# A change to a kernel

A Trainium2 kernel in raw Bass. Each change is traced through the code before it is run; then its result is given, and at the end why.

## The inputs

From the reference program:

~~~python
kernel_name = 'mk_hybrid_d1_jaxref_r4_ea9ce1'
~~~

The reference program's inputs, by name, type and shape:

~~~text
L0_attn_a_x: float32 [4, 1024, 512]
L0_attn_a_in_proj_w: float32 [2192, 512]
L0_attn_a_conv_w: float32 [1152, 4]
L0_attn_a_conv_b: float32 [1152]
L0_attn_a_dt_bias: float32 [16]
L0_attn_a_A_log: float32 [16]
L0_attn_a_D: float32 [16]
L0_attn_a_norm_w: float32 [1024]
L0_attn_a_out_proj_w: float32 [512, 1024]
L0_attn_b_in_proj_w: float32 [512, 2368]
L0_attn_b_conv_w: float32 [1280, 4]
L0_attn_b_conv_b: float32 [1280]
L0_attn_b_A_log: float32 [64]
L0_attn_b_D: float32 [64]
L0_attn_b_dt_bias: float32 [64]
L0_attn_b_norm_w: float32 [1024]
L0_attn_b_out_proj_w: float32 [1024, 512]
L0_ffn_in_gamma: float32 [512]
L0_ffn_in_beta: float32 [512]
L0_ffn_agg_w: float32 [512, 512]
L0_ffn_agg_b: float32 [512]
L0_ffn_pn_gamma: float32 [512]
L0_ffn_pn_beta: float32 [512]
L0_ffn_d1_w: float32 [512, 2048]
L0_ffn_d1_b: float32 [2048]
L0_ffn_d2_w: float32 [2048, 512]
L0_ffn_d2_b: float32 [512]
L0_ffn_bc_w: float32 [512, 512]
L0_ffn_bc_b: float32 [512]
L0_ffn_gate_w: float32 [512, 512]
L0_ffn_gate_b: float32 [512]
L0_ffn_out_gamma: float32 [512]
L0_ffn_out_beta: float32 [512]
~~~

## The kernel

This version passes the check below. Parts that the changes do not touch are left out, as marked.

~~~python
from contextlib import ExitStack
import concourse.bass as bass
from concourse import mybir
F32 = mybir.dt.float32
F32R = mybir.dt.float32r
BF16 = mybir.dt.bfloat16
ALU = mybir.AluOpType
ACT = mybir.ActivationFunctionType
P = 128
DM = 512
KD = DM // P
E = 1024
KE = E // P
BATCH, SEQ = 4, 1024
TOK = BATCH * SEQ
SUP = 256
NSUP = TOK // SUP
SUP_PER_BATCH = SEQ // SUP
TAPS = 4
HALO = TAPS - 1
LN_EPS = 1e-5
FLOOR = -104.0
# ... lines 23 to 28 stand in the diff
    def __call__(self, name):
        if name not in self.named:
            self.named[name] = self.program.enter_context(self.nc.semaphore(f"{self.tag}_{name}"))
        return self.named[name]
    def clear(self, eng):
        for s in self.named.values():
            eng.sem_clear(s)
def keep_running(nc, bank, ident, count):
    for _ in range(count):
        nc.tensor.matmul(bank[:, 0:P], ident[:], ident[:], start=True, stop=True)
class Steps:
    def __init__(self):
        self.base, self.n = 0, 0
    def next(self):
        self.n += 1
# ... lines 44 to 60 left out
def newton_rsqrt_column(nc, link, r, v, tmp):
    link(nc.vector.tensor_scalar(tmp, r, r, v, ALU.mult, ALU.mult))
    link(nc.vector.tensor_scalar(tmp, tmp, -0.5, 1.5, ALU.mult, ALU.add))
# ... lines 64 to 69 left out
def arenas(nc, ctx):
    words = {"w": KD * (2 * E + 2 * P + 64), "cv": 10 * SUP, "pre": 10 * (HALO + SUP), "z": KE * SUP, "x": 4 * DM}
# ... lines 72 to 78 left out
def mixer_inputs(arena, cfg):
    return cut(arena["x"], 0, 2, DM), cut(arena["w"], 0, KD, cfg.proj)
def ffn_inputs(arena):
    return {"d1": cut(arena["w"], 0, KD, 2048), "agg": cut(arena["cv"], 0, KD, DM), "gate": cut(arena["pre"], 0, KD, DM),
            "x_in": [cut(arena["z"], 0, 4, DM), cut(arena["x"], 0, 4, DM)],
# ... lines 84 to 98 left out
def load_in(sp, x_in, w_in, xs_src, w, x_loaded, xbc_loaded):
    sp.dma_start(x_in[:], xs_src[0]).then_inc(x_loaded, 16)
# ... lines 101 to 107 left out
class FirstNorm:
    def __init__(self, nc, c, arena, cfg, signals):
        self.nc, self.norm, self.root = nc, c["norm"], c["root"]
        self.x_in, self.xn = mixer_inputs(arena, cfg)[0], cut(arena["x"], 2 * DM, 2, DM)
        self.x_loaded, self.var_ready, self.r0_ready, self.xn_ready = (
            signals(k) for k in ("x_loaded", "var_ready", "r0_ready", "xn_ready"))
    def on_vector(self, dve, link):
        stats, mv, ln_v, ln_r = (self.norm[k] for k in ("stats", "mv", "ln_v", "ln_r"))
        dve.wait_ge(self.x_loaded, 16)
        self.nc.vector.bn_stats(stats[:, 0, :], self.x_in[:, 0, :])
        link(self.nc.vector.bn_stats(stats[:, 1, :], self.x_in[:, 1, :]))
        self.nc.vector.bn_aggr(mv[:, 0, :], stats[:, 0, :])
        link(self.nc.vector.bn_aggr(mv[:, 1, :], stats[:, 1, :]))
        self.nc.vector.tensor_scalar(ln_v[:], mv[:, :, 1], LN_EPS, None, ALU.add).then_inc(self.var_ready, 1)
        dve.wait_ge(self.r0_ready, 1)
        for j in range(2):
            self.nc.vector.tensor_scalar(self.xn[:, j, :], self.x_in[:, j, :], mv[:, j, 0:1], ln_r[:, j:j + 1],
# ... lines 125 to 129 left out
class FirstGroup:
    def __init__(self, nc, c, arena, signals):
        self.nc, self.norm = nc, c["ffn_norm"]
        self.x_in = ffn_inputs(arena)["x_in"][0]
        self.x_loaded, self.stats_ready, self.scale_chain, self.shift_ready, self.x1_ready = (
            signals(k) for k in ("x_loaded0", "stats_ready", "scale_chain", "shift_ready", "x1_ready"))
    def on_vector(self, dve, link):
        stats, mv = self.norm["stats"], self.norm["mv"]
        dve.wait_ge(self.x_loaded, 16)
        for t in range(4):
            ins = self.nc.vector.bn_stats(stats[:, t, :], self.x_in[:, t, :])
# ... lines 141 to 144 left out
    def on_gpsimd(self, pool):
# ... lines 146 to 148 left out
        self.nc.gpsimd.tensor_scalar(v_in[:], mv[:, :, 1], LN_EPS, None, ALU.add).then_inc(self.scale_chain, 1)
# ... lines 150 to 153 left out
    def on_scalar(self, act):
        shift, r_in = self.norm["shift"], self.norm["r_in"]
        act.wait_ge(self.shift_ready, 1)
        for t in range(4):
            self.nc.scalar.activation(self.x_in[:, t, :], self.x_in[:, t, :], ACT.Identity, bias=shift[:, t:t + 1],
                                      scale=r_in[:, t:t + 1]).then_inc(self.x1_ready, 1)
def build_constants(nc, ctx, ffn_w, mixers, weights, arena, mixer_signals, x_src, warm_bank):
    def sb(name, shape, dt=F32):
        return ctx.enter_context(nc.sbuf_tensor(name, shape, dt))
    c = {}
    c["ident"] = sb("ident", [P, P])
    c["tri_le"] = sb("tri_le", [P, P])
    c["tri_gt"] = sb("tri_gt", [P, P])
    c["ones"] = sb("ones", [P, P])
    c["mean_w"] = sb("mean_w", [P, P])
    c["root"] = sb("root", [P, 2])
    c["norm"] = {k: sb(k, shape) for k, shape in (("stats", [P, 2, 6]), ("mv", [P, 2, 2]), ("ln_v", [P, 2]), ("ln_r", [P, 2]))}
    c["ffn_norm"] = {k: sb(f"ffn_{k}", shape) for k, shape in (
# ... lines 172 to 177 stand in the diff
    c["keep"] = sb("keep", [P, NSUP + 1])
    c["quad_row"] = sb("quad_row", [P, 1])
    hd = sb("hd", [P, 2, 4, 16])
    low = sb("low", [P, 8, 8])
    lrow = sb("lrow", [P, 16, 4])
    c["ffn"] = {k: sb(k, [P, KD]) for k in ("in_gamma", "in_beta", "agg_b", "pn_gamma", "pn_beta", "d2_b", "gate_b", "bc_b")}
    c["ffn"]["d1_b"] = sb("d1_b", [P, 16])
    c["ffn_loaded"], c["ffn_count"] = ctx.enter_context(nc.semaphore("ffn_loaded")), 16 * 12
    c["ffn_w"] = ffn_w
    c["weights"] = weights
    c["vectors"] = {m.tag: vectors(sb, m) for m in mixers}
    c["vectors_loaded"] = {m.tag: ctx.enter_context(nc.semaphore(f"vectors_loaded_{m.tag}")) for m in mixers}
    c["norm_loaded"] = {m.tag: ctx.enter_context(nc.semaphore(f"norm_loaded_{m.tag}")) for m in mixers}
    made, built = (ctx.enter_context(nc.semaphore(n)) for n in ("const_made", "const_built"))
    first_norm = FirstNorm(nc, c, arena, mixers[0], mixer_signals)
    with nc.Block() as block:
        @block.sync
        def _(sp):
            w = weights[mixers[0].tag]
            x_in, w_in = mixer_inputs(arena, mixers[0])
            load_in(sp, x_in, w_in, by_supertile(x_src), w, mixer_signals("x_loaded"), mixer_signals("xbc_loaded"))
# ... lines 199 to 205 left out
        def _(pool):
# ... lines 207 to 211 left out
            for t, v in (("ident", 0.0), ("tri_le", 1.0), ("tri_gt", 1.0), ("ones", 1.0), ("mean_w", 1.0 / DM),
# ... lines 213 to 240 left out
        def _(dve):
            dve.wait_ge(made, c["steps"])
            nc.vector.tensor_reduce(c["of_head"][:], hd[:].rearrange("p o e c -> p (o e) c"), mybir.AxisListType.X, ALU.add).then_inc(built, 1)
            nc.vector.tensor_reduce(c["low_row"][:], low[:].rearrange("p a b -> p (a b)"), mybir.AxisListType.X, ALU.add
                                    ).then_inc(built, 1)
            nc.vector.tensor_reduce(c["l_row"][:], lrow[:].rearrange("p a b -> p (a b)"), mybir.AxisListType.X, ALU.add
                                    ).then_inc(built, 1)
            nc.vector.tensor_reduce(c["quad_row"][:], c["ident"][:].rearrange("p (q e) -> p e q", e=32)[:, 0:1, :],
                                    mybir.AxisListType.X, ALU.add).then_inc(built, 1)
            dve.wait_ge(built, 4)
            nc.vector.tensor_scalar(c["sign_row"][:], c["low_row"][:], -2.0, 1.0, ALU.mult, ALU.add).then_inc(built, 1)
            nc.vector.tensor_scalar(c["s_row"][:], c["l_row"][:], -1.0, 1.0, ALU.mult, ALU.add).then_inc(built, 1)
# ... lines 253 to 260 left out
def mixer_phase(nc, sig, before, cfg, c, arena, later, psum, x_src, x_dst, w):
# ... lines 262 to 264 left out
    FOLD = 2 * N == P
    PADDED = HP < 32
    DECAYS, NP = 4, NS // 2
    GCOL = 2 * N if FOLD else 0
    ident, tri_le, tri_gt, ones = c["ident"], c["tri_le"], c["tri_gt"], c["ones"]
    xs_src = x_src.rearrange("(s j p) d -> s p j d", p=P, j=2)
    tile_src, tile_dst = (x.rearrange("(t p) d -> t p d", p=P) for x in (x_src, x_dst))
    ctx = ExitStack()
    with ctx:
        def sb(name, shape, dt=F32):
            return ctx.enter_context(nc.sbuf_tensor(f"{cfg.tag}_{name}", shape, dt))
        x_in, w_in = mixer_inputs(arena, cfg)
        w_out = sb("w_out", [P, KE, DM])
        conv_w, conv_b, norm_w, dt_bias, a_log, d_skip = (c["vectors"][cfg.tag][k] for k in (
            "conv_w", "conv_b", "norm_w", "dt_bias", "A_log", "D"))
# ... lines 280 to 286 stand in the diff
        pre = cut(arena["pre"], 0, NB, HALO + SUP)
        cv = cut(arena["cv"], 0, NB, SUP)
        xs = sb("xs", [P, KE, SUP])
        bcs = sb("bcs", [P, 2, SUP])
        z_raw = cut(arena["z"], 0, KE, SUP)
        zs = sb("zs", [P, KE, SUP])
        raw, sp_e = sb("raw", [P, 2, H]), sb("sp_e", [P, 2, H])
        dt = sb("dt", [P, 2, H])
        a_step = sb("a_step", [P, 2, H])
        aa = sb("aa", [P, ND, 2, NS, 4, 8])
        xt = sb("xt", [P, 2, E])
        bt = sb("bt", [P, 2, N])
        xdt = sb("xdt", [P, 2, H // 2, 48]) if PADDED else sb("xdt", [P, 2, H, HP])
        cs3 = sb("cs3", [P, 3, 2, H])
        e3 = sb("e3", [P, 3, 2, H])
        gt = sb("gt", [P, 2, P])
        hi = sb("hi", [P, NSET, P], F32R)
        parts, l_side = sb("parts", [P, NSET, P]), sb("l_side", [P, NSET, P])
        decay = sb("decay", [P, DECAYS, 8, P])
        y1 = sb("y1", [P, E])
        skip = sb("skip", [P, E])
        xw = sb("xw", [P, E])
        state = sb("state", [P, E // 2]) if FOLD else sb("state", [P, E])
        e_fold = sb("e_fold", [P, 2, H // 2]) if FOLD else None
        yz = sb("yz", [P, KE, P])
        sq = sb("sq", [P, KE, P])
        rs = sb("rs", [P, P])
        rv, rr, rt = sb("rv", [P, 1]), sb("rr", [P, 1]), sb("rt", [P, 1])
        kcol = sb("kcol", [P, 1])
# ... lines 316 to 321 stand in the diff
        setup_a = sig("setup_a")
        x_loaded = sig("x_loaded")
        res_loaded = [sig("res_loaded0"), sig("res_loaded1")]
        stored = [sig("stored0"), sig("stored1")]
        v_chain = sig("v_chain")
        a_chain = sig("a_chain")
        var_ready = sig("var_ready")
        r0_ready = sig("r0_ready")
        xn_ready = sig("xn_ready")
        work_full = sig("work_full")
        xnT_ready = sig("xnT_ready")
        raw_ready = sig("raw_ready")
        nabs_ready = sig("nabs_ready")
        sp_ready = sig("sp_ready")
# ... lines 336 to 439 left out
        class Section:
            def __init__(self, uses, base, parity, i, n, ln, before):
                self.uses, self.base, self.parity = uses, base, parity
                self.i, self.n, self.ln, self.before = i, n, ln, before
# ... lines 444 to 449 left out
        LAST = LOOP + (NSUP - 2) * len(loop_uses)
# ... lines 451 to 457 left out
        def last_but_one():
            sec = body(NSUP - 3)
            sec.ln = None
            return sec
        def last():
            return Section(last_uses, LAST, LOOP % 2, NSUP - 1, None, None, (loop_uses[-2:], NSUP - 2, NSUP - 1))
        def epilogue():
            return Section(epi_steps, LAST + len(last_uses), (LOOP + len(last_uses)) % 2, NSUP, None, None,
                           (last_uses[-2:], NSUP - 1, None))
# ... lines 467 to 502 left out
        with nc.Block() as block:
            @block.sync
            def _(sp):
                for s in stored:
                    sp.sem_inc(s, STORED)
                if later:
                    load_z(sp, w_in, w, sig("z_loaded"))
                sp.dma_start(w_out[:], w["out_proj"].rearrange("(k p) n -> p k n", p=P)).then_inc(out_loaded, 16)
                def load_x(m):
                    sp.wait_ge(xn_ready, FREE + 2 * m)
                    sp.dma_start(x_in[:], xs_src[m]).then_inc(x_loaded, 16)
                def load_res(i, j):
                    sp.wait_ge(stored[j], STORED + 16 * i)
                    sp.dma_start(x_res[:, j, :], tile_src[2 * i + j]).then_inc(res_loaded[j], 16)
                def store(i, j):
                    sp.wait_ge(out_done, FREE + 2 * i + j + 1)
                    sp.dma_start(tile_dst[2 * i + j], x_res[:, j, :]).then_inc(stored[j], 16)
# ... lines 520 to 528 left out
                def load_next_phase():
                    to, fw = ffn_inputs(arena), c["ffn_w"]
                    sp.wait_ge(silu_done, FREE + 3 * NSUP)
                    sp.wait_ge(halo_done, FREE + NSUP)
                    sp.dma_start(to["agg"], fw["agg_w"].rearrange("(k p) n -> p k n", p=P)).then_inc(before("w_agg"), 16)
                    sp.dma_start(to["gate"], fw["gate_w"].rearrange("(k p) n -> p k n", p=P)).then_inc(before("w_gate"), 16)
                    sp.wait_ge(work_full, last().full("zzb"))
                    sp.dma_start(to["d1"], fw["d1_w"].rearrange("(k p) n -> p k n", p=P)).then_inc(before("w_d1"), 16)
                    sp.wait_ge(zs_done, NSUP)
                    for t in stored:
                        sp.wait_ge(t, STORED + 16 * 2)
                    sp.dma_start(to["x_in"][0], by_group(x_dst)[0]).then_inc(before("x_loaded0"), 16)
                    for t in stored:
                        sp.wait_ge(t, STORED + 16 * 4)
                    sp.dma_start(to["x_in"][1], by_group(x_dst)[1]).then_inc(before("x_loaded1"), 16)
                    sp.wait_ge(stored[1], STORED + 16 * (SUP_PER_BATCH * (BATCH - 1)))
                    sp.dma_start(c["last"][0:BATCH - 1], x_dst.rearrange("(b s) d -> b s d", b=BATCH)[0:BATCH - 1, SEQ - 1, :]
                                 ).then_inc(before("last_loaded"), 16)
                load_x(1)
                load_res(0, 0)
                with nc.allow_non_contiguous_dma(reason="small vectors"):
                    load_norm(sp, c["vectors"][cfg.tag], w, c["norm_loaded"][cfg.tag])
                if later:
                    with nc.allow_non_contiguous_dma(reason="small vectors"):
# ... lines 553 to 558 stand in the diff
                    step(r + 1, r + 3, r, r + 2)
                step(NSUP - 2, None, NSUP - 3, NSUP - 1)
                load_next_phase()
                step(NSUP - 1, None, NSUP - 2, None)
# ... lines 563 to 570 stand in the diff
                    for k in range(KD):
                        mm = nc.tensor.matmul(dst, w_in[:, k, col:col + m], xnT[:, k, :],
                                              start=(k == 0), stop=(k == KD - 1))
                    return mm
                def b_times_c(bank):
                    for j in range(2):
                        mm = nc.tensor.matmul(bank[:, GCOL + j * P:GCOL + (j + 1) * P], bcs[0:N, 0, j * P:(j + 1) * P],
                                              bcs[0:N, 1, j * P:(j + 1) * P], start=True, stop=True)
                    return mm
                def use(name, sec):
                    i, n = sec.i, sec.n
                    idx = sec.uses.index(name)
                    if idx >= 2:
                        freed(pe, sec.uses[idx - 2], i, n)
                    elif sec.before:
                        names, bi, bn = sec.before
# ... lines 587 to 603 left out
                    elif name[0] == "z":
                        for place, b in enumerate(Z_BLOCKS[name]):
# ... lines 606 to 613 left out
                    elif name == "sums":
                        pe.wait_ge(aa_ready, n + 1)
                        for k, tri in enumerate((tri_le, tri_gt, ones)):
# ... lines 617 to 752 left out
                pe.sem_inc(ydiag_done, FREE + 2)
# ... lines 754 to 759 left out
                with pe.Fori(0, NSUP - 3) as r:
# ... lines 761 to 764 left out
                pe.wait_ge(exp_done, FREE + 2 * NSUP * NS)
                keep_running(nc, seg[0], ident, 10)
            @block.scalar
            def _(act):
# ... lines 769 to 985 left out
                        sums_exp(sec.n)
                        silus(sec)
                for s in (xnT_ready, tap_ready, z_ready, silu_done, xt_ready, bt_ready, seg_taken, exp_done, sq_done,
                          e3_ready):
                    act.sem_inc(s, FREE)
                sec = prologue()
                xnT_copy(sec, 0)
                xnT_copy(sec, 1)
                if not later:
                    nc.scalar.preload_act_table_set(EXP_LN_TABLE)
                act.wait_ge(setup_v, 1)
                nc.scalar.activation(a_low[:], a_low[:], ACT.Exp)
                nc.scalar.activation(a_high[:], a_high[:], ACT.Exp).then_inc(setup_a, 1)
                softplus(sec)
# ... lines 1000 to 1005 stand in the diff
                silus(sec)
                supertile(first(), False, True)
                per = 3
                base = steps.section(0)
                with act.Fori(0, NSUP - 3) as r:
                    steps.section(r * per + base)
                    supertile(body(r), True, True)
                    assert steps.n == per, steps.n
                steps.section((NSUP - 3) * per + base)
                supertile(last_but_one(), True, True)
                supertile(last(), True, False)
                square(2 * NSUP - 1)
                out_rsqrt(2 * NSUP - 1)
                first_group.on_scalar(act)
            @block.vector
            def _(dve):
# ... lines 1022 to 1025 left out
                def norm_stats(n):
                    dve.wait_ge(x_loaded, 16 * n + 16)
                    nc.vector.bn_stats(stats[:, 0, :], x_in[:, 0, :])
                    link(nc.vector.bn_stats(stats[:, 1, :], x_in[:, 1, :]))
# ... lines 1030 to 1032 left out
                    nc.vector.tensor_scalar(ln_v[:], mv[:, :, 1], LN_EPS, None, ALU.add).then_inc(var_ready, 1)
                def norm_apply(n):
                    dve.wait_ge(r0_ready, n + 1)
                    dve.wait_ge(xnT_ready, FREE + 2 * n)
                    for j in range(2):
                        nc.vector.tensor_scalar(xn[:, j, :], x_in[:, j, :], mv[:, j, 0:1], ln_r[:, j:j + 1],
                                                ALU.subtract, ALU.mult).then_inc(xn_ready, 1)
                def dt_raw(sec):
                    dve.wait_ge(work_full, sec.full("dt"))
                    nc.vector.tensor_tensor(raw[:], sec.bank("dt")[:, 0:2 * H].rearrange("p (j h) -> p j h", j=2),
                                            dt_bias[:].unsqueeze(1).to_broadcast([P, 2, H]), ALU.add
# ... lines 1044 to 1047 left out
                def dt_finish(sec):
                    dve.wait_ge(sp_ready, sec.n + 1)
                    link(nc.vector.scalar_tensor_tensor(out=dt[:], in0=raw[:], scalar=0.0, in1=sp_e[:],
                                                        op0=ALU.max, op1=ALU.add))
# ... lines 1052 to 1056 left out
                def conv_blocks(sec, group):
                    dve.wait_ge(tap_ready, FREE + sec.n * NB + group[-1] + 1)
                    for t in range(HALO):
                        for b in group:
                            m = cfg.blocks[b][1]
                            ins = nc.vector.scalar_tensor_tensor(
                                out=cv[0:m, b, :], in0=pre[0:m, b, t:t + SUP], scalar=conv_w[0:m, b, t:t + 1],
                                in1=cv[0:m, b, :], op0=ALU.mult, op1=ALU.add)
# ... lines 1065 to 1123 left out
                def small_sums(sec, j):
# ... lines 1125 to 1128 left out
                    nc.vector.scalar_tensor_tensor(out=flat[1], in0=sums_of, scalar=c["low_row"][0:R],
                                                   in1=flat[0].bitcast(F32), op0=ALU.mult, op1=ALU.add
                                                   ).then_inc(hilo_ready, 1)
                def exponent_sides(tile):
# ... lines 1133 to 1135 left out
                    nc.vector.tensor_scalar(flat[1], flat[0], c["l_row"][0:R], c["s_row"][0:R], ALU.mult, ALU.add
                                            ).then_inc(l_side_ready, 1)
                    nc.vector.tensor_scalar(lhs[0:R, 0:NSET, :].rearrange("p k l -> p (k l)"), flat[0],
                                            c["s_row"][0:R], c["l_row"][0:R], ALU.mult, ALU.add).then_inc(lhs_ready, 1)
# ... lines 1140 to 1166 left out
                def state_add(sec, j):
                    tile = 2 * sec.i + j
                    dve.wait_ge(dec_done, FREE + tile + 1)
                    if FOLD:
                        dve.wait_ge(work_full, sec.full(f"state{j}"))
                        nc.vector.tensor_tensor(state[:], state[:], sec.bank(f"state{j}")[:, :], ALU.add
                                                ).then_inc(state_ready, 2)
                        return
                    for q in range(2):
# ... lines 1176 to 1178 left out
                        nc.vector.tensor_tensor(half, half, sec.bank(name)[0:N, :], ALU.add
# ... lines 1180 to 1193 left out
                def rms_var(sec, name):
                    dve.wait_ge(work_full, sec.full(name))
                    nc.vector.tensor_scalar(rv[:], sec.bank(name)[:, 0:1], 1.0 / E, cfg.eps, ALU.mult, ALU.add
# ... lines 1197 to 1200 left out
                def out_add(sec, name, i, j):
                    dve.wait_ge(res_loaded[j], 16 * i + 16)
                    dve.wait_ge(work_full, sec.full(name))
                    nc.vector.scalar_tensor_tensor(out=x_res[:, j, :], in0=sec.bank(name)[:, :], scalar=rr[:],
                                                   in1=x_res[:, j, :], op0=ALU.mult, op1=ALU.add
# ... lines 1206 to 1330 left out
                for s in (xn_ready, raw_ready, conv_done, halo_done, xdt_done, hilo_ready, y1_ready, state_ready,
                          yz_done, out_done, rs_ready, rv_ready, m_ready):
                    dve.sem_inc(s, FREE)
# ... lines 1334 to 1342 left out
                else:
                    dve.sem_inc(conv_scaled, 1)
                dve.wait_ge(conv_scaled, 1)
                dve.wait_ge(setup_a, 1)
                dve.sem_inc(y1_added, FREE)
# ... lines 1348 to 1364 left out
                with dve.Fori(0, NSUP - 3) as r:
# ... lines 1366 to 1368 left out
                steps.section((NSUP - 3) * per + base)
# ... lines 1370 to 1374 left out
                out_scale(2 * NSUP - 1)
                first_group.on_vector(dve, link)
                out_add(sec, "pout", NSUP - 1, 1)
            @block.gpsimd
            def _(pool):
# ... lines 1380 to 1387 left out
                def tile_steps(i, j, ln=None):
# ... lines 1389 to 1413 left out
                    nc.gpsimd.tensor_tensor(y1[:], y1[:], skip[:], ALU.add).then_inc(y1x_ready, 1)
# ... lines 1415 to 1435 left out
                for s in (skip_done, y1x_ready, dec_done, kept, xw_ready, folded):
                    pool.sem_inc(s, FREE)
# ... lines 1438 to 1441 left out
                with pool.Fori(0, NSUP - 3) as r:
                    tile_steps(r + 1, 0, ln=r + 3 if NP > 1 else None)
                    tile_steps(r + 1, 1, ln=None if NP > 1 else r + 3)
                for i in (NSUP - 2, NSUP - 1):
# ... lines 1446 to 1448 left out
def ffn_phase(nc, sig, before, tag, c, arena, following, psum, x_src, x_dst, w):
    K_STEPS, HID = 4, 2048
    KH = HID // P
# ... lines 1452 to 1454 left out
    NT = 4
    GT = NT * P
    GROUPS = TOK // GT
# ... lines 1458 to 1465 left out
    assert GROUPS == 2 * BATCH and AHEAD < K_STEPS and sum(FIRST) + sum(map(sum, PRODUCTS)) == RAW * KD * KD
    EPS = 1e-6
    ident = c["ident"]
    src_t = x_src.rearrange("(g t p) d -> g p t d", p=P, t=NT)
    dst_t = x_dst.rearrange("(g t p) d -> g p t d", p=P, t=NT)
    ctx = ExitStack()
    with ctx:
        def sb(name, shape, dt=F32):
            return ctx.enter_context(nc.sbuf_tensor(f"{tag}_{name}", shape, dt))
        loaded = ffn_inputs(arena)
        d1_w, agg_w, gate_w, x_in = loaded["d1"], loaded["agg"], loaded["gate"], loaded["x_in"]
        d2_w, bc_w = sb("d2_w", [P, KH, DM]), sb("bc_w", [P, KD, DM])
        in_gamma, in_beta, pn_gamma, pn_beta = (c["ffn"][k] for k in ("in_gamma", "in_beta", "pn_gamma", "pn_beta"))
        agg_b, d2_b, d1_b, gate_b, bc_b = (c["ffn"][k] for k in ("agg_b", "d2_b", "d1_b", "gate_b", "bc_b"))
        gamma_row, beta_row = sb("out_gamma_row", [P, DM]), sb("out_beta_row", [P, DM])
        x_res0 = sb("x_res", [P, NT, DM])
        x1 = sb("x1", [P, NT, DM])
        own = [(sb(f"x1T{k}", [P, KD, GT]), sb(f"gate{k}", [P, KD, GT])) for k in range(AHEAD)]
        tq = sb("tq", [P, NT, DM])
        stats, mv, v_in, r_in, neg_mean, shift, root = (c["ffn_norm"][k] for k in (
            "stats", "mv", "v_in", "r_in", "neg_mean", "shift", "root"))
        stats2, mv2, r_out = sb("stats2", [P, NT, 6]), sb("mv2", [P, NT, 2]), sb("r_out", [P, NT])
        v_out = sb("v_out", [P, NT])
        carrier = sb("carrier", [P, 1])
        last = c["last"]
        l_stats, l_mv, l_v, l_r = (sb(k, [BATCH, m]) for k, m in (("l_stats", 6), ("l_mv", 2), ("l_v", 1), ("l_r", 1)))
        th, cen, sq, msg = (sb(k, [P, KD, BATCH]) for k in ("th", "cen", "sq", "msg"))
        th_sum, sq_sum = (sb(k, [P, BATCH]) for k in ("th_sum", "sq_sum"))
        tt = sb("tt", [P, KD, COLS])
        m_v, m_r = sb("m_v", [P, BATCH]), sb("m_r", [P, BATCH])
# ... lines 1496 to 1502 stand in the diff
        gate = [own[n][1][:] for n in range(AHEAD)] + [inner[2 * k + 1] for k in range(4)] + [own[0][1][:]]
        seg, ybank, work = psum["seg"], psum["y"], psum["work"]
        first_norm = FirstNorm(nc, c, arena, *following[:2]) if following else None
        col_ps = seg[0][:, 512:512 + KD * BATCH]
        hid_rows_ps = seg[0][:, 0:512]
        hid_ps = seg[1][:, 0:512]
        delta_ps = seg[0][:, 0:DM]
        mean_ps, var_ps = seg[1][:, 0:BATCH], seg[1][:, 512:512 + BATCH]
        o_ps = [seg[k // 2][:, (k % 2) * 512:(k % 2 + 1) * 512] for k in range(NT)]
        rows_loaded = sig("rows_loaded")
        w_agg, w_gate, w_d1, w_d2, w_bc = (sig(k) for k in ("w_agg", "w_gate", "w_d1", "w_d2", "w_bc"))
        last_loaded = sig("last_loaded")
        x_loaded = [sig("x_loaded0"), sig("x_loaded1")]
        res_loaded = [sig("res_loaded0"), sig("res_loaded1")]
        stored = [sig("stored0"), sig("stored1")]
        v_chain, p_chain = sig("v_chain"), sig("p_chain")
        rows_var, rows_r, rows_ready = sig("rows_var"), sig("rows_r"), sig("rows_ready")
        lastT_full, t_ready = sig("lastT_full"), sig("t_ready")
        col_full, th_ready = sig("col_full"), sig("th_ready")
        mean_full, sq_ready, var_full = sig("mean_full"), sig("sq_ready"), sig("var_full")
        mvar_ready, mr_ready = sig("mvar_ready"), sig("mr_ready")
        hid_full, pre_ready, hid_ready = sig("hid_full"), sig("pre_ready"), sig("hid_ready")
        hid_rows_full, hid_rows_ready = sig("hid_rows_full"), sig("hid_rows_ready")
        delta_full, delta_ready = sig("delta_full"), sig("delta_ready")
        msg_ready = sig("msg_ready")
        stats_ready, shift_ready = sig("stats_ready"), sig("shift_ready")
        x1_ready, x1T_full, x1T_ready = sig("x1_ready"), sig("x1T_full"), sig("x1T_ready")
# ... lines 1530 to 1535 stand in the diff
            def _(sp):
                def load_res(n):
                    if n >= 2:
# ... lines 1539 to 1560 stand in the diff
                    cfg, signals, mw = following
                    to_x, to_w = mixer_inputs(arena, cfg)
                    sp.wait_ge(x1_ready, NT * GROUPS)
                    sp.wait_ge(o_full, NT * 5)
                    sp.wait_ge(stored[0], 16)
                    load_in(sp, to_x, to_w, by_supertile(x_dst), mw, signals("x_loaded"), signals("xbc_loaded"))
                    return lambda: load_z(sp, to_w, mw, signals("z_loaded"))
                for n in range(GROUPS):
                    store(n)
                    if n + 2 < GROUPS:
                        load_res(n + 2)
                    if n == 4 and following:
# ... lines 1573 to 1580 stand in the diff
                    pe.wait_ge(x1_ready, NT * n + t + 1)
                    if NT * n + t >= 2:
                        pe.wait_ge(x1T_ready, NT * n + t - 1)
                    x_norm = x1 if n else x_in[0]
                    for k in range(KD):
                        mm = nc.tensor.transpose(work[t % 2][:, k * P:(k + 1) * P], x_norm[:, t, k * P:(k + 1) * P],
                                                 ident[:])
                    mm.then_inc(x1T_full, 1)
                def logits(n, m, ks=range(KD)):
                    for k in ks:
                        if k == 0:
                            pe.wait_ge(x1T_ready, NT * n + NT)
                            if NT * n + m >= 2:
                                pe.wait_ge(gate_taken, NT * n + m - 1)
# ... lines 1595 to 1637 left out
                pe.wait_ge(t_ready, 1)
# ... lines 1639 to 1643 left out
                for step in range(K_STEPS):
# ... lines 1645 to 1650 left out
                    pe.wait_ge(t_ready, step + 2)
# ... lines 1652 to 1676 left out
                pe.wait_ge(t_ready, K_STEPS + 2)
                pe.wait_ge(w_bc, 16)
                row_product(bc_w)
                to_columns(K_STEPS + 2)
                for n in range(RAW, GROUPS):
                    for m in range(KD):
                        if m == TURN_AT[n]:
                            for t in range(NT):
                                back(0 if n == RAW else n - 1, t)
                                if n + 1 < GROUPS:
# ... lines 1687 to 1691 left out
                for t in range(NT):
                    back(GROUPS - 1, t)
                if following:
                    keep_running(nc, work[0], ident, 28)
                    pe.wait_ge(done, NT * GROUPS)
                    keep_running(nc, work[0], ident, 4)
            @block.scalar
            def _(act):
                def norm(n, t):
# ... lines 1701 to 1704 left out
                    nc.scalar.activation(x1[:, t, :], x_in[n % 2][:, t, :], ACT.Identity, bias=shift[:, t:t + 1],
                                         scale=r_in[:, t:t + 1]).then_inc(x1_ready, 1)
                    if t == NT - 1 and n + 2 < GROUPS:
                        act.wait_ge(x1_ready, NT * (n + 1))
                        act.dma_start(x_in[n % 2][:], src_t[n + 2]).then_inc(x_loaded[n % 2], 16)
                def x1T_copy(n, t):
                    act.wait_ge(x1T_full, NT * n + t + 1)
                    if t == 0 and n == GROUPS - 1:
# ... lines 1713 to 1715 left out
                def sigmoid(n, m):
                    act.wait_ge(gate_full, KD * n + m + 1)
                    if m == 0 and n == GROUPS - 1:
                        act.wait_ge(o_full, NT)
                    nc.scalar.activation(gate[n][:, m, :], ybank[:, (m % 2) * 512:(m % 2 + 1) * 512], ACT.Sigmoid,
                                         bias=gate_b[:, m:m + 1]).then_inc(gate_taken, 1)
                def keep_logits(step, places):
                    first = sum(FIRST) + sum(map(sum, PRODUCTS[:step])) + sum(PRODUCTS[step][:PLACES.index(places[0])])
                    past = first + sum(PRODUCTS[step][PLACES.index(x)] for x in places)
                    for u in range(first // KD, past // KD):
                        n, m = divmod(u, KD)
                        act.wait_ge(gate_full, u + 1)
                        nc.scalar.activation(gate[n][:, m, :], ybank[:, (m % 2) * 512:(m % 2 + 1) * 512], ACT.Identity,
                                             bias=gate_b[:, m:m + 1]).then_inc(gate_taken, 1)
                def sigmoid_kept(n):
                    for m in range(KD):
# ... lines 1732 to 1737 stand in the diff
                for step in range(K_STEPS):
                    if 1 <= step < AHEAD:
                        for t in range(NT):
                            x1T_copy(step, t)
                    keep_logits(step, PLACES[:3])
                    act.wait_ge(pre_ready, step + 1)
                    nc.scalar.activation(hid[:, :, 0:BATCH], hid[:, :, 0:BATCH], ACT.Gelu).then_inc(hid_ready, 1)
                    keep_logits(step, PLACES[3:])
                    if step + 1 <= AHEAD:
                        for t in range(NT):
                            norm(step + 1, t)
                nc.scalar.preload_act_table_set("sigmoid_and_others")
                act.wait_ge(gate_taken, RAW * KD)
                for n in range(RAW):
                    sigmoid_kept(n)
                for n in range(RAW, GROUPS):
                    for m in range(KD):
                        if m == TURN_AT[n] and n + 1 < GROUPS:
                            for t in range(NT):
                                x1T_copy(n + 1, t)
                            if n + 2 == GROUPS - 1:
# ... lines 1759 to 1761 left out
                    if n + 2 < GROUPS - 1:
# ... lines 1763 to 1765 left out
            def _(dve):
# ... lines 1767 to 1775 left out
                def sum_blocks(dst, src):
                    return nc.vector.tensor_reduce(dst[:], src[:].rearrange("p k b -> p b k"), mybir.AxisListType.X, ALU.add)
                def normalise_last():
# ... lines 1779 to 1781 left out
                    nc.vector.tensor_scalar(l_v[:], l_mv[:, 1:2], 1.0 + EPS, LN_EPS * EPS, ALU.mult, ALU.add
# ... lines 1783 to 1785 left out
                    link(nc.vector.tensor_reduce(batch_of[:], ident[:].rearrange("p (q c) -> p c q", c=COLS)[:, 0:BATCH, :],
                                                 mybir.AxisListType.X, ALU.add))
# ... lines 1788 to 1790 left out
                def statistics(n):
                    dve.wait_ge(x_loaded[n % 2], 16 * (n // 2 + 1))
                    for t in range(NT):
                        ins = nc.vector.bn_stats(stats[:, t, :], x_in[n % 2][:, t, :])
# ... lines 1795 to 1802 left out
                def gated(n, m):
# ... lines 1804 to 1808 left out
                    nc.vector.scalar_tensor_tensor(out=gate[n][:, m, :], in0=gate[n][:, m, :], scalar=msg[:, m, b:b + 1],
                                                   in1=x1T[n][:, m, :], op0=ALU.mult, op1=ALU.add).then_inc(o_ready, 1)
                def back_statistics(n):
                    for t in range(NT):
                        dve.wait_ge(o_full, NT * n + t + 1)
                        ins = nc.vector.bn_stats(stats2[:, t, :], o_ps[t])
                    link(ins)
                    nc.vector.memset(carrier[:], 0.0)
                    for t in range(NT):
                        ins = nc.vector.bn_aggr(mv2[:, t, :], stats2[:, t, :])
                    ins.then_inc(stats2_ready, 1)
                def centre(n, t):
                    if t == 0:
                        dve.wait_ge(stats2_ready, n + 1)
                    nc.vector.scalar_tensor_tensor(out=tq[:, t, :], in0=o_ps[t], scalar=mv2[:, t, 0:1], in1=gamma_row[:],
                                                   op0=ALU.subtract, op1=ALU.mult).then_inc(tq_ready, 1)
                def finish(n, t):
                    if t == 0:
# ... lines 1827 to 1833 stand in the diff
                normalise_last()
                dve.wait_ge(lastT_full, 1)
                dve.wait_ge(c["ffn_loaded"], c["ffn_count"])
                col3 = col_ps.rearrange("p (k b) -> p k b", k=KD)
                link(nc.vector.tensor_tensor(t4, col3, over_b(in_gamma), ALU.mult))
                nc.vector.tensor_tensor(t4, t4, over_b(in_beta), ALU.add).then_inc(t_ready, 1)
                dve.wait_ge(delta_full, 1)
                nc.vector.tensor_copy(delta_rows[:], delta_ps).then_inc(delta_ready, 1)
                dve.wait_ge(col_full, 1)
                link(nc.vector.tensor_tensor(th[:], col3, over_b(agg_b), ALU.add))
                sum_blocks(th_sum, th).then_inc(th_ready, 1)
                for step in range(K_STEPS):
                    ahead = step + 1
                    dve.wait_ge(mean_full, step + 1)
                    dve.wait_ge(th_ready, step + 1)
                    link(nc.vector.scalar_tensor_tensor(out=cen[:], in0=mean_ps.unsqueeze(1).to_broadcast(
                        [P, KD, BATCH]), scalar=-1.0, in1=th[:], op0=ALU.mult, op1=ALU.add))
# ... lines 1851 to 1854 left out
                    nc.vector.tensor_scalar(m_v[:], var_ps, EPS, None, ALU.add).then_inc(mvar_ready, 1)
                    dve.wait_ge(mr_ready, step + 1)
                    link(nc.vector.tensor_tensor(cen[:], cen[:], over_k(m_r), ALU.mult))
                    nc.vector.tensor_tensor(t4, cen[:], over_b(pn_beta), ALU.add).then_inc(t_ready, 1)
# ... lines 1859 to 1865 left out
                    nc.vector.tensor_tensor(hid[:, :, 0:BATCH],
                                            hid_ps.rearrange("p (k b) -> p k b", k=KH)[:, :, 0:BATCH],
                                            over_b(d1_b, KH), ALU.add).then_inc(pre_ready, 1)
                    if ahead <= AHEAD:
                        aggregate(ahead)
                    link(nc.vector.tensor_tensor(th[:], th[:], over_b(d2_b), ALU.add))
# ... lines 1872 to 1874 left out
                    added = nc.vector.tensor_tensor(th[:], th[:], col3, ALU.add)
                    if ahead < K_STEPS:
# ... lines 1877 to 1879 left out
                dve.wait_ge(th_ready, K_STEPS + 1)
                nc.vector.tensor_copy(t4, th[:]).then_inc(t_ready, 1)
                dve.wait_ge(delta_full, K_STEPS + 2)
                nc.vector.tensor_copy(delta_rows[:], delta_ps).then_inc(delta_ready, 1)
                dve.wait_ge(col_full, K_STEPS + 2)
                nc.vector.tensor_tensor(msg[:], col3, over_b(bc_b), ALU.add).then_inc(msg_ready, 1)
# ... lines 1886 to 1890 left out
                for n in range(GROUPS):
# ... lines 1892 to 1906 left out
                    if RAW <= n + 1 < GROUPS and n + 1 not in EARLY:
                        for m in range(KD):
                            if following and n + 1 == GROUPS - 2 and m == KD - 1:
                                dve.wait_ge(x1_ready, NT * GROUPS)
                                first_norm.on_vector(dve, link)
                            gated(n + 1, m)
                    if 0 < n and ah < GROUPS:
# ... lines 1914 to 1916 left out
            def _(pool):
                count = [0]
                def link(ins):
                    count[0] += 1
                    ins.then_inc(p_chain, 1)
                    pool.wait_ge(p_chain, count[0])
                def in_scale(n):
                    pool.wait_ge(stats_ready, n + 1)
                    if n >= 1:
                        pool.wait_ge(x1_ready, NT * n)
                    nc.gpsimd.tensor_scalar(neg_mean[:], mv[:, :, 0], -1.0, None, ALU.mult)
                    link(nc.gpsimd.tensor_scalar(v_in[:], mv[:, :, 1], LN_EPS, None, ALU.add))
                    link(nc.gpsimd.tensor_tensor(r_in[:], v_in[:], root[:], ALU.pow))
                    nc.gpsimd.tensor_tensor(shift[:], neg_mean[:], r_in[:], ALU.mult).then_inc(shift_ready, 1)
# ... lines 1931 to 1937 stand in the diff
                    if n >= 1:
                        pool.wait_ge(done, NT * n)
                    link(nc.gpsimd.tensor_scalar(v_out[:], mv2[:, :, 1], EPS, None, ALU.add))
                    nc.gpsimd.tensor_tensor(r_out[:], v_out[:], root[:], ALU.pow).then_inc(r_out_ready, 1)
                pool.wait_ge(rows_var, 1)
                nc.gpsimd.tensor_tensor(l_r[:], l_v[:], root[0:BATCH, 0:1], ALU.pow).then_inc(rows_r, 1)
                for step in range(K_STEPS):
                    pool.wait_ge(mvar_ready, step + 1)
                    nc.gpsimd.tensor_tensor(m_r[:], m_v[:], root[:], ALU.pow).then_inc(mr_ready, 1)
# ... lines 1947 to 1952 stand in the diff
                        pool.wait_ge(o_ready, KD * RAW)
                        add_beta(1, (0, 1))
                        out_scale(0)
                        add_beta(1, (2, 3))
                        in_scale(AHEAD + 1)
                        continue
                    if following and n == GROUPS - 2:
                        first_norm.on_gpsimd(pool)
                    ahead = NT if n + AHEAD < GROUPS else NT - 1
                    if n >= 2:
                        pool.wait_ge(o_ready, KD * (n + 1))
                        pool.wait_ge(done, NT * n)
                        add_beta(n, range(ahead))
                    out_scale(n)
                    if n >= 2:
                        add_beta(n, range(ahead, NT))
                        if n + AHEAD < GROUPS:
                            in_scale(n + AHEAD)
STAGES = "AFBF"
def build(nc, out, **a):
    x_mid = [nc.dram_tensor(f"x_mid{k}", (TOK, DM), F32).ap() for k in range(3)]
# ... lines 1974 to 1981 left out
    with ExitStack() as ctx:
# ... lines 1983 to 1992 left out
        for k, stage in enumerate(STAGES):
# ... lines 1994 to 1998 left out
            else:
                following = (mixer_b, mixer_signals, weights["b"]) if k == 1 else None
                ffn_phase(nc, ffn_signals, mixer_signals, f"f{k}", c, arena, following, psum, src, dst, part("L0_ffn_"))
_OUTS = [((BATCH, SEQ, DM), "float32")]
# ... lines 2003 to 2021 left out
~~~

## The check

Each version is built for the chip and then run in the instruction-level simulator with its race detector on. The run must end, and the outputs must be finite and agree with the reference within bounds. A version can fail by a data race, a semaphore race, a deadlock, NaN or inf, wrong values, a read of memory that it has not written, or a refusal by the build. The simulator fills memory that was never written with NaN and refuses most reads of bytes that still belong to an earlier tile.

## Change 1, to the kernel above

~~~diff
--- before.py
+++ after.py
@@ -23,6 +23,7 @@
 FREE = 2
 EXP_LN_TABLE = "natural_log_exp_and_others"
 STORED = 16
+GROUP_STORES = 16 * (TOK // 512 // 2)
 class Signals:
     def __init__(self, nc, program, tag):
         self.nc, self.program, self.tag, self.named = nc, program, tag, {}
@@ -172,6 +173,7 @@
         ("stats", [P, 4, 6]), ("mv", [P, 4, 2]), ("v_in", [P, 4]), ("r_in", [P, 4]), ("neg_mean", [P, 4]),
         ("shift", [P, 4]), ("root", [P, 4]))}
     c["last"] = sb("ffn_last", [BATCH, DM])
+    c["x_res"] = sb("mixer_x_res", [P, 2, DM])
     c["of_head"] = sb("of_head", [P, 8])
     c["low_row"], c["sign_row"] = sb("low_row", [P, 1]), sb("sign_row", [P, 1])
     c["l_row"], c["s_row"] = sb("l_row", [P, 1]), sb("s_row", [P, 1])
@@ -280,7 +282,7 @@
         small_loaded = c["vectors_loaded"][cfg.tag]
         a_low, a_high = sb("a_low", [P, H]), sb("a_high", [P, H])
         lhs, rhs = sb("lhs", [P, 2, P], F32R), [sb(f"rhs{k}", [P, 8, P], F32R) for k in range(2)]
-        x_res = sb("x_res", [P, 2, DM])
+        x_res = c["x_res"]
         stats, mv, ln_v, ln_r = (c["norm"][k] for k in ("stats", "mv", "ln_v", "ln_r"))
         xn = cut(arena["x"], 2 * DM, 2, DM)
         xnT = sb("xnT", [P, KD, SUP])
@@ -316,6 +318,7 @@
         carrier = sb("carrier", [P, 1])
         work, seg, ybank = psum["work"], psum["seg"], psum["y"]
         first_group = FirstGroup(nc, c, arena, before)
+        group_landed = sig("group_landed")
         xbc_loaded, z_loaded, out_loaded = sig("xbc_loaded"), sig("z_loaded"), sig("out_loaded")
         conv_scaled, w_out_ready = sig("conv_scaled"), sig("w_out_ready")
         setup_v = sig("setup_v")
@@ -553,6 +556,9 @@
                         load_ffn_vectors(sp, c["ffn"], c["ffn_w"], c["ffn_loaded"])
                         load_vectors(sp, c["vectors"][later.tag], c["weights"][later.tag], later.H,
                                      c["vectors_loaded"][later.tag])
+                if not later:
+                    sp.wait_ge(before("stored1"), GROUP_STORES + 16)
+                    sp.sem_inc(group_landed, 1)
                 before.clear(sp)
                 step(0, 2, None, 1)
                 with sp.Fori(0, NSUP - 3) as r:
@@ -563,8 +569,6 @@
                 sp.wait_ge(out_done, FREE + 2 * NSUP)
                 sp.dma_start(c["last"][BATCH - 1:BATCH], x_res[P - 1:P, 1, :]).then_inc(before("last_loaded"), 16)
                 store(NSUP - 1, 1)
-                for s in stored:
-                    sp.wait_ge(s, STORED + 16 * NSUP)
             @block.tensor
             def _(pe):
                 def project(dst, col, m):
@@ -1000,6 +1004,8 @@
                 act.wait_ge(conv_scaled, 1)
                 for b in range(NB):
                     block_copy(sec, b)
+                if not later:
+                    act.wait_ge(group_landed, 1)
                 for name in Z_ORDER[:4]:
                     z_copy(sec, name)
                 sums_exp(0)
@@ -1496,7 +1502,9 @@
         hid = sb("hid", [P, KH, COLS])
         hid_rows, delta_rows = loaded["rows"]
         batch_of = sb("batch_of", [P, BATCH])
-        x_res = [x_res0, bc_w]
+        homes = [x_res0, bc_w]
+        def x_res(n):
+            return x_in[0] if n == GROUPS - 1 else homes[n % 2]
         inner = [d1_w[:, k, :].rearrange("p (k t) -> p k t", k=KD) for k in range(KD)] + \
             [d2_w[:, 4 * k:4 * k + 4, :] for k in range(KD)]
         x1T = [own[n][0][:] for n in range(AHEAD)] + [inner[2 * k] for k in range(4)] + [own[0][0][:]]
@@ -1530,6 +1538,7 @@
         gate_full, gate_taken, raw_ready = sig("gate_full"), sig("gate_taken"), sig("raw_ready")
         o_ready, o_full = sig("o_ready"), sig("o_full")
         stats2_ready, r_out_ready = sig("stats2_ready"), sig("r_out_ready")
+        rows_landed = sig("rows_landed")
         res_beta, tq_ready, done = sig("res_beta"), sig("tq_ready"), sig("done")
         with nc.Block() as block:
             @block.sync
@@ -1539,22 +1548,27 @@
                         sp.wait_ge(stored[n % 2], 16 * (n // 2))
                     elif n == 1:
                         sp.wait_ge(delta_full, K_STEPS + 2)
-                    sp.dma_start(x_res[n % 2][:], src_t[n]).then_inc(res_loaded[n % 2], 16)
+                    if n == GROUPS - 1:
+                        sp.wait_ge(x1_ready, NT * n)
+                    sp.dma_start(x_res(n)[:], src_t[n]).then_inc(res_loaded[n % 2], 16)
                 def store(n):
                     if n == GROUPS - 1:
                         for h in range(2):
                             sp.wait_ge(done, NT * n + 2 * (h + 1))
-                            sp.dma_start(dst_t[n][:, 2 * h:2 * h + 2], x_res[n % 2][:, 2 * h:2 * h + 2]
+                            sp.dma_start(dst_t[n][:, 2 * h:2 * h + 2], x_res(n)[:, 2 * h:2 * h + 2]
                                          ).then_inc(stored[n % 2], 16)
                         return
                     sp.wait_ge(done, NT * (n + 1))
-                    sp.dma_start(dst_t[n], x_res[n % 2][:]).then_inc(stored[n % 2], 16)
+                    sp.dma_start(dst_t[n], x_res(n)[:]).then_inc(stored[n % 2], 16)
                 sp.dma_start(d2_w[:], w["d2_w"].rearrange("(k p) n -> p k n", p=P)).then_inc(w_d2, 16)
                 sp.dma_start(bc_w[:], w["bc_w"].rearrange("(k p) n -> p k n", p=P)).then_inc(w_bc, 16)
                 for dst, name in ((gamma_row, "out_gamma"), (beta_row, "out_beta")):
                     sp.dma_start(dst[:], w[name].rearrange("(a d) -> a d", a=1).to_broadcast([P, DM])
                                  ).then_inc(rows_loaded, 16)
                 load_res(0)
+                for k in range(2):
+                    sp.wait_ge(before(f"stored{k}"), STORED + 16 * NSUP)
+                sp.sem_inc(rows_landed, 1)
                 load_res(1)
                 before.clear(sp)
                 def load_next_phase():
@@ -1573,8 +1587,8 @@
                         load_rest = load_next_phase()
                     if n == 5 and following:
                         load_rest()
-                for k, s in enumerate(stored):
-                    sp.wait_ge(s, 16 * (GROUPS // 2) + 16 * k)
+                sp.wait_ge(stored[0], GROUP_STORES)
+                sp.wait_ge(stored[1], GROUP_STORES - 16 if following else GROUP_STORES + 16)
             @block.tensor
             def _(pe):
                 def prepare(n, t):
@@ -1732,6 +1746,7 @@
                         nc.scalar.activation(gate[n][:, m, :], gate[n][:, m, :], ACT.Sigmoid).then_inc(raw_ready, 1)
                 for t in range(NT):
                     x1T_copy(0, t)
+                act.wait_ge(rows_landed, 1)
                 act.dma_start(x_in[0][:], src_t[2]).then_inc(x_loaded[0], 16)
                 nc.scalar.preload_act_table_set("gelu_and_others")
                 act.wait_ge(c["ffn_loaded"], c["ffn_count"])
@@ -1827,7 +1842,7 @@
                         dve.wait_ge(r_out_ready, n + 1)
                     dve.wait_ge(res_beta, NT * n + t + 1)
                     dve.wait_ge(tq_ready, NT * n + t + 1)
-                    xr = x_res[n % 2][:, t, :]
+                    xr = x_res(n)[:, t, :]
                     nc.vector.scalar_tensor_tensor(out=xr, in0=tq[:, t, :], scalar=r_out[:, t:t + 1], in1=xr,
                                                    op0=ALU.mult, op1=ALU.add).then_inc(done, 1)
                 t4 = tt[:, :, 0:BATCH]
@@ -1931,7 +1946,7 @@
                 def add_beta(n, tiles=range(NT)):
                     pool.wait_ge(res_loaded[n % 2], 16 * (n // 2 + 1))
                     for t in tiles:
-                        nc.gpsimd.tensor_tensor(x_res[n % 2][:, t, :], x_res[n % 2][:, t, :], beta_row[:], ALU.add
+                        nc.gpsimd.tensor_tensor(x_res(n)[:, t, :], x_res(n)[:, t, :], beta_row[:], ALU.add
                                                 ).then_inc(res_beta, 1)
                 def out_scale(n):
                     pool.wait_ge(stats2_ready, n + 1)
@@ -1947,6 +1962,7 @@
                     if step + 1 <= AHEAD:
                         in_scale(step + 1)
                 pool.wait_ge(rows_loaded, 32)
+                pool.wait_ge(t_ready, K_STEPS + 1)
                 add_beta(0)
                 for n in range(GROUPS):
                     if n == 0:
~~~

### Trace

1. Hunks in order.
- New constant `GROUP_STORES = 16 * (TOK // 512 // 2)` = 64.
- `c["x_res"]` [P,2,DM] F32 becomes a constant. The mixer's own `x_res` allocation goes, and the name is bound to the shared tensor.
- Mixer: new semaphore `group_landed`. When `not later`, SP waits on the ffn's `stored1` for 80, then increments it.
- Mixer SP: the final wait on `stored` is dropped.
- Mixer ACT: waits `group_landed` before the first `z_copy`.
- FFN: `x_res` becomes a function. Group 7 lives in `x_in[0]` (arena z); even groups use `x_res0`, and 1, 3, 5 use `bc_w`.
- FFN: new `rows_landed`. `load_res(7)` also waits `x1_ready` 28. SP waits on the mixer's stores after `load_res(0)`.
- FFN end waits become `stored[0]` 64 and `stored[1]` 48 (following) or 80.
- ACT waits `rows_landed` before its DMA of `src_t[2]`.
- `finish` and `add_beta` use `x_res(n)`. Pool waits `t_ready` 5 before `add_beta(0)`.

2. Mixer tail. `store(15, 0)` and `store(15, 1)` may be in flight when the block ends, as may the SBUF copy into `c["last"]`. They read `x_res`. Could the FFN's new tensors overlay it? `x_res` now comes from the constants' context, so no FFN tensor gets those bytes. The next writer is the following mixer's `load_res(0, j)`, after the FFN's SP has waited for `STORED + 16 * NSUP` = 272. Count: 16 from `sem_inc` plus 16 stores of 16 = 272, reached exactly. Store 14 had landed earlier, since `load_res(15, j)` waits 16 + 240 = 256. No two stores share a semaphore in flight.

3. DRAM reads in the FFN before the 272 wait. `load_res(0)` reads rows 0-511, which are tiles 0-3, stores i = 0 and 1. The mixer's SP waited `STORED + 16 * 2` on both semaphores before loading `x_in[0]`, so these rows have landed. `load_res(1)` comes after the 272 waits. ACT's `src_t[2]` sits behind `act.wait_ge(rows_landed, 1)`, and its later loads (`src_t[n + 2]` in `norm`) follow on the same engine. The `last` rows come from supertiles 3, 7 and 11, waited at 16 + 192.

4. Can `rows_landed` deadlock? SP order is `load_res(0)`, two waits, `sem_inc`, then `load_res(1)`, which waits `delta_full` 6. The increment precedes the long wait, so ACT gets through the table preload and the steps, and `delta_full` is reached. `before.clear(sp)` follows the 272 waits, so no increment of `stored` can arrive after the clear. `rows_landed` belongs to the ffn signals, which mixer B's `before.clear(sp)` returns to 0 before the second FFN. `group_landed` is a mixer signal and is cleared in the next FFN.

5. Group 7 in `x_in[0]`. Users of arena z are groups 0, 2, 4 and 6. ACT's last load into `x_in[0]` is `src_t[6]` after norm 4; n = 5 loads group 7 into `x_in[1]`, and n = 6 loads nothing. `load_res(7)` waits `x1_ready` 28 = 4 x 7, so norm 6, the last reader, has completed. DVE's `bn_stats` of group 6 precedes norm 6 through `shift_ready`. PE reads `x_in[0]` only for n = 0, and `x1T_copy(0, t)` precedes ACT's reload.
Could that wait block SP? It stands after `store(5)`. Norm 6 needs neither the residual of 7 nor `store(6)`, and with `following` SP has already waited for 32 at n = 4.

6. `res_loaded[1]` for n = 7 asks 16 x 4 = 64: loads 1, 3, 5 and 7, matching `n % 2`. Load 7 still waits `stored[1]` 48, so load 5 was long done. `x_in[0]` is cut as [P, 4, DM], so the `[:, t, :]` and `[:, 2h:2h+2]` slices fit. `add_beta` on GpSimd has only SBUF operands, which is legal. SP's halves wait `done` 30 and 32, so the data is complete.

7. FFN tail. `stored[0]` takes groups 0, 2, 4, 6 = 64. `stored[1]` takes 1, 3, 5 = 48 plus two halves = 80. Can the 48 be met by the halves while store 5 is still in flight? The Trainium skill, in its DMA page, warns that two DMAs sharing a semaphore can fill each other's count. Here `load_res(7)` already made SP wait for 48 before either half was issued, so store 5 had landed. The wait is redundant and safe, and `bc_w` and `x_res0` may be freed. For the last FFN, 64 and 80 cover everything.

8. In mixer B the two halves may still read arena z and write rows 3584-4095 of `x_dst`. The visible writer of `z_raw` is `z_copy` on ACT, preceded by `act.wait_ge(group_landed, 1)`. SP increments it only after `stored1` reaches 64 + 16 = 80, all increments present, so the read of arena z is finished. `load_in` and `load_z` write arenas x and w. The body of `z_copy` is left out, but its prologue calls are after the wait. SP's early loads are `load_x(1)` (rows 256-511) and `load_res(0, 0)`; supertiles 14 and 15 come many steps after the 80 wait.
Can SP stall before the increment? `load_x(1)` needs `xn_ready` FREE + 2: the first norm in the FFN gave 2 and DVE adds FREE before its work. Nothing there depends on ACT's z copies.
The clear of the ffn signals follows the wait of 80, so a late increment cannot survive it. In mixer A the branch is off and no group store is pending.

9. Pool's `t_ready` wait of 5: DVE gives 1 before the loop and 1 per step, hence 5 after step 3. That step needs `mr_ready` 4, which Pool has already issued. No cycle. The sixth increment comes later and is not needed here.

10. Space. The mixer total is unchanged, as `x_res` only moved. The FFN phase gains 4096 bytes. Words per partition:
- Arenas: 9472 + 2560 + 2590 + 2048 + 2048 = 18718.
- Large FFN tensors: d2 8192, bc 2048, rows 1024, `x_res0`, `x1` and `tq` 6144, and `own` with AHEAD = 3 (eight `x1T` entries need it) 12288, giving 29696.
- Small FFN tensors, with COLS = 512/16 = 32: about 775.
- Constants with the new 1024: 2584, plus both mixers' vectors, whose code is left out. With H up to 64 that is about 516.
Sum: 18718 + 29696 + 775 + 2584 + 516 = 52289 words = 209156 bytes. The Trainium skill puts usable SBUF at about 208 KiB, leaving about 3,700 bytes. Roughly 80 small tensors rounded up to 32 bytes cost perhaps 1 to 2 KiB. It fits, narrowly, and the vectors part is an estimate.

11. Weighing. No fault was found. The riskiest new access is the in-flight store of group 7 from arena z across the phase boundary; it is closed by `sp.wait_ge(before("stored1"), GROUP_STORES + 16)` with `act.wait_ge(group_landed, 1)`. What remains is the FFN's tight space and the left-out lines. The version is expected to pass.

Verdict before the run: it passes the check (chance of passing: 82 in 100).

### Result

The version passed the check. It also gave the right result on a Trainium2 chip.

## Why change 1 passed

A near version failed with a data race:

~~~text
RaceCondition: Single-core race (core 0)
WRITE(b_aa) without proper synchronization with prior op READ(f1_x_res) that updates f_stored0 to 64, but this WRITE only waited on f_stored0 >= 48. The prior op is SDMA packets on HWDGE queue of SP (qSPDynamicHW) engines 0,1,2,3,4,5,6,7,8,9,10,11,12,13,14,15 (#129 on engine 0).
Prior Instruction I-3427 :  SP DMACopy wait:S[f_done]>=28 out=[dt.float32@x_mid1_set+1572864:[[512, 128], [65536, 4], [1, 512]]] in=[dt.float32@f1_x_res_set:[[2048, 128], [512, 4], [1, 512]]] queue=qSPDynamicHW mode=Copy oob_is_err=True cce_op=AluOpType.bypass single_packet=False ant_dge_precooked=True  update:S[f_stored0]+=16
[cut]
~~~

From that version to this one:

~~~diff
--- before.py
+++ after.py
@@ -558,6 +558,5 @@
                                      c["vectors_loaded"][later.tag])
                 if not later:
-                    for k in range(2):
-                        sp.wait_ge(before(f"stored{k}"), GROUP_STORES + 16 * k)
+                    sp.wait_ge(before("stored1"), GROUP_STORES + 16)
                     sp.sem_inc(group_landed, 1)
                 before.clear(sp)
@@ -1589,7 +1588,6 @@
                     if n == 5 and following:
                         load_rest()
-                if not following:
-                    for k, s in enumerate(stored):
-                        sp.wait_ge(s, GROUP_STORES + 16 * k)
+                sp.wait_ge(stored[0], GROUP_STORES)
+                sp.wait_ge(stored[1], GROUP_STORES - 16 if following else GROUP_STORES + 16)
             @block.tensor
             def _(pe):
~~~

Group 6's store could most easily have broken. It reads `x_res0`, a tensor that belongs to the FFN phase and whose bytes the next mixer reuses. `done` >= 28 only lets the store start. What shows that its read has ended is `stored[0]`, which reaches 64 after groups 0, 2, 4 and 6.

The near version had the closing waits only under `if not following`. Its message names READ(f1_x_res), which takes `f_stored0` to 64, against WRITE(b_aa), which had waited only for 48. Its mixer also waited for both counts, but that wait sat in the mixer's SP program and reached ACT through `group_landed`. It did not order the `b_aa` write.

The passing version puts `sp.wait_ge(stored[0], GROUP_STORES)` at the end of SP's FFN program, before the phase's memory is reused. For `stored[1]`, 48 is enough: it covers groups 1, 3 and 5. Group 7's two halves read `x_in[0]` in arena z. They may cross into the mixer, where SP's wait for 80 and ACT's `group_landed` wait hold the first `z_copy`.

The deciding rule comes from the code and the message: bytes that a store reads may be overwritten by a compute instruction, such as the `b_aa` write, only once that read is known to have ended, which here the wait for the store's full count shows. The DMA skill page agrees that only the full count shows completion. In the earlier kernel, waits for 64 and 80 on every FFN protected both buffers.

The trace in hindsight. The forecast was right.

Step 7 decided it: it counts `stored[0]` to 64, shows that `load_res(7)` had already waited for 48 on `stored[1]`, and so frees `x_res0` and `bc_w`. It gave the 64 little weight, although the near run shows that this wait is the one that matters. Step 11 ranked group 7's crossing store as the riskiest access; step 8 closes it.

Step 10 recounts to 52289 words, 209156 bytes and about 3,700 bytes left. Its 516 words for the vectors and its padding were estimates over left-out code; the successful build settles that the kernel fits. Step 8 relied on the printed call sites of `z_copy`, since its body is left out. The pass, with the race detector on, and the correct chip result support that step.

To carry over. When a phase-end wait on stores is narrowed so that some may cross the boundary, list for each store the buffer it reads and whether the next phase reuses those bytes. Keep the full-count wait at the boundary for every phase-owned buffer, because a later wait on one engine does not by itself order writes by the others.
